# A change to a kernel

A Trainium2 kernel in raw Bass. Each change is traced through the code before it is run; then its result is given, and at the end why.

## The inputs

The reference program's inputs, by name, type and shape:

~~~text
x: float32 [6250, 64]
src: int32 [200000]
dst: int32 [200000]
edge_attr_8: float32 [200000, 8]
edge_attr_9: float32 [200000, 9]
L0_gnn_W_in: float32 [64, 64]
L0_gnn_b_in: float32 [64]
L0_gnn_W_l: float32 [3, 64, 128]
L0_gnn_b_l: float32 [3, 64]
L0_gnn_gamma_l: float32 [3, 64]
L0_gnn_beta_l: float32 [3, 64]
L1_gnn_W1: float32 [81, 128]
L1_gnn_b1: float32 [128]
L1_gnn_W2: float32 [128, 128]
L1_gnn_b2: float32 [128]
L1_gnn_W3: float32 [128, 64]
L1_gnn_b3: float32 [64]
L1_gnn_U1: float32 [128, 128]
L1_gnn_ub1: float32 [128]
L1_gnn_ln1_g: float32 [128]
L1_gnn_ln1_b: float32 [128]
L1_gnn_U2: float32 [128, 64]
L1_gnn_ub2: float32 [64]
L1_gnn_ln2_g: float32 [64]
L1_gnn_ln2_b: float32 [64]
L1_gnn_G: float32 [128, 64]
L1_gnn_gb: float32 [64]
~~~

## The kernel

This version passes the check below. Parts that the changes do not touch are left out, as marked.

~~~python
from contextlib import ExitStack
import concourse.bass as bass
from concourse import mybir
F32 = mybir.dt.float32
BF16 = mybir.dt.bfloat16
FP16 = mybir.dt.float16
I32 = mybir.dt.int32
U32 = mybir.dt.uint32
ALU = mybir.AluOpType
ACT = mybir.ActivationFunctionType
AX = mybir.AxisListType
P = 128
N_NODES, D, HID = 6250, 64, 128
N_EDGES, N_ATTR, LAYERS = 200000, 17, 3
J = -(-N_NODES // P)
# ... lines 16 to 20 left out
SLOTS = 4
# ... lines 22 to 36 left out
ET = EPAD // P
WD = 6
WB = -(-P // WD)
LAST_WD = (P - (WB - 2) * WD) // 2
BLOCKS = 5
WQ = BLOCKS * WB
WG = -(-J // BLOCKS)
NW = WQ * WG
WT = 2
WE = WT * P
GE = 8
EROWS = EPAD // GE - P // GE + 1
WCOLS = WD * J
# ... lines 50 to 63 stand in the diff
READ_AT = 16
RING = 4
BODIES = J // RING
LGROUPS = BODIES + 1
PARTS = 3
FIRST_COLS = PARTS * (D + 1)
HALVES = (0, (J + 1) // 2), ((J + 1) // 2, J)
MAX_RANGE = 40.0
NORM_MAX = 8.0
LN_EPS = 1e-5
SUM_EPS = 1e-30
LEAST_SUM = 1e-18
END_GROUPS = [(0, 7), (7, 7), (14, 7), (21, 7), (28, 7), (35, 7), (42, 4), (46, 3)]
# ... lines 77 to 94 left out
def build(nc, x_in, dst_in, prev_in, first_in, src_in, rows_in, attr_in, w_in, v_in, out):
    with ExitStack() as ctx:
        def sb(name, shape, dt=F32):
            return ctx.enter_context(nc.sbuf_tensor(name, shape, dt))
# ... lines 99 to 107 left out
        count_d = nc.dram_tensor("count_d", (J, P, J * P), FP16).ap()
        weights = sb("weights", [P, W_TOTAL])
        rowvec = sb("rowvec", [P, V_TOTAL])
        ident = sb("ident", [P, P])
        neg_ident = sb("neg_ident", [D, D])
        ones = sb("ones", [P, P])
        shift = sb("shift", [P, P])
        wrap = sb("wrap", [P, P])
        upto = sb("upto", [P, P])
        src_all = sb("src_all", [P, ET + SLOTS * TB], I32)
        xres = sb("xres", [P, J, D])
        hbuf = sb("hbuf", [P, J, D])
        ybuf = sb("ybuf", [P, J, D])
        wide = sb("wide", [P, J, P])
        ends = sb("ends", [P, J, P])
        mean, var, rstd, end_tile, end_f, start_f, has, degree = (sb(n, [P, J]) for n in (
            "mean", "var", "rstd", "end_tile", "end_f", "start_f", "has", "degree"))
        end_idx = sb("end_idx", [P, J], I32)
        stage = sb("stage", [P, 2, GT, P])
        stageT = sb("stageT", [P, 2, GT * P])
        idx = sb("idx", [P, SLOTS, TB], I32)
        m_idx = sb("m_idx", [P, LOOP, TB], I32)
        win_no, win_base = sb("win_no", [P, WG], I32), sb("win_base", [P, WG])
        lane_i, lane_f, step_22, lane_block = sb("lane_i", [P, 1], I32), sb("lane_f", [P, 1]), sb("step_22", [P, BLOCKS - 1], I32), sb("lane_block", [P, 8])
        win_last, win_tile, win_edge, win_after = (sb(n, [P, WG]) for n in ("win_last", "win_tile", "win_edge", "win_after"))
        win_int = sb("win_int", [P, WG], I32)
# ... lines 134 to 140 stand in the diff
        extreme = sb("extreme", [P, 2 * D])
        w3T = extreme[0:D, :]
        diag = sb("diag", [P, 2 * D])
        bound = sb("bound", [P, LAYERS * D])
        peak = sb("peak", [P, 4])
        shift_c = sb("shift_c", [P, D])
        use_counts = sb("use_counts", [P, 1], I32)
        arena = sb("arena", [P, 20368])
        def carve(at, n, parts=P):
            return arena[0:parts, at:at + n]
        rows = carve(0, BODY).rearrange("p (k t f) -> p k t f", k=SLOTS, t=TB)
        outrow = carve(2048, BODY).rearrange("p (k t f) -> p k t f", k=SLOTS, t=TB)
        segmask = carve(4096, BODY).rearrange("p (k e) -> p k e", k=SLOTS)
        scan = carve(6144, BODY + 1)
        top = carve(8208, BODY + 1, D)
        bufA = carve(10272, BODY).rearrange("p (k e) -> p k e", k=SLOTS)
        bufB = carve(12320, BODY).rearrange("p (k e) -> p k e", k=SLOTS)
        attrT = carve(14368, BODY, N_ATTR).rearrange("p (k e) -> p k e", k=SLOTS)
        slots_at = 0
        def ring(n, parts=P):
            nonlocal slots_at
            slots_at += n * BE
            return carve(slots_at - n * BE, n * BE, parts).rearrange("p (k e) -> p k e", k=n)
# ... lines 164 to 166 left out
        m_out = carve(slots_at, OUT_RING * TB * ROW).rearrange("p (k t f) -> p k t f", k=OUT_RING, t=TB)
        of_h, of_rows = (carve(n * J * ROW, J * ROW).rearrange("p (j f) -> p j f", j=J) for n in range(2))
        hT = wide[0:D + 2, :, :].rearrange("p j f -> p (j f)")
        drop_l, keep_l, dst_l, prev_l = (carve(n * ET, ET) for n in range(4))
        dst_l, prev_l = dst_l.bitcast(I32), prev_l.bitcast(I32)
        first_squares = carve(4 * ET, J * D).rearrange("p (j d) -> p j d", j=J)
        WIN_AT = 4 * ET + J * D
        win_rows = carve(WIN_AT, WG * P, WQ).bitcast(I32).rearrange("p (c e) -> p c e", c=WG)
        win_upto = carve(WIN_AT + WG * P, WG * P, WQ).rearrange("p (c e) -> p c e", c=WG)
        iota_i = carve(WIN_AT + 2 * WG * P, WCOLS).bitcast(I32)
        key_hi = [carve(4 * ET + n * WE, WE, WQ).bitcast(I32).rearrange("p (i e) -> p i e", i=WT) for n in range(2)]
        firsts = carve(16416, ET).bitcast(I32)
        win_edges = wide[0:WQ, :, :].rearrange("p j f -> p (j f)")[:, 0:2 * WG * WE].bitcast(I32)
        win_dst, win_src = (win_edges.rearrange("p (g i two e) -> p g i two e", g=WG, i=WT, two=2)[:, :, :, n, :]
                            for n in range(2))
        key_a, key_b = (ends[0:WQ, :, :].rearrange("p j f -> p (j f)")[:, n * WG * WE:(n + 1) * WG * WE]
                        .rearrange("p (g i e) -> p g i e", g=WG, i=WT) for n in range(2))
# ... lines 184 to 198 stand in the diff
        first_sums = wide[:, :, 0:D + 1]
        over_wide = wide[:, :, :].rearrange("p j f -> p (j f)")
        parts = [flat.bitcast(BF16).rearrange("p (a c) -> p a c", a=J)
                 for flat in (carve(at, J * PARTS * D // 2), over_wide[:, 0:J * PARTS * D // 2])]
        last_shift = diag[:, 0:D]
        ps = ctx.enter_context(nc.psum_tensor("ps", [P, 8, 512], F32))
        xT = [ps[:, k, :] for k in range(SLOTS)]
        back = [ps[:, SLOTS + k, :] for k in range(SLOTS)]
        m_in, m_term, m_back = ([ps[:, b + k, :] for k in range(n)] for b, n in ((0, 2), (2, TERM_RING), (2 + TERM_RING, 2)))
        def W(name):
            a, r, c = W_COLS[name]
            return weights[0:r, a:a + c]
        def V(name, a=0, n=None):
            s, c = V_COLS[name]
            return rowvec[:, s + a:s + a + (c if n is None else n)]
# ... lines 214 to 232 left out
        hot_ready, win_counted, block_part, block_free, bank_free = (sem(n) for n in (
            "hot_ready", "win_counted", "block_part", "block_free", "bank_free"))
        src_hot_ready, act_hot_ready, square_ready = (sem(n) for n in ("src_hot_ready", "act_hot_ready", "square_ready"))
        block_stored = [sem(f"block_stored{r}") for r in range(2)]
        block_loaded = [sem(f"block_loaded{r}") for r in range(RING)]
        exp_in, exp_done, rest_ready, part_done, parts_ready, block_used, sums_read = (sem(n) for n in (
            "exp_in", "exp_done", "rest_ready", "part_done", "parts_ready", "block_used", "sums_read"))
# ... lines 240 to 244 left out
        either = iter([hot_ready, win_counted, block_part, block_free, bank_free, src_hot_ready, act_hot_ready, square_ready,
# ... lines 246 to 302 left out
        def tiles(k):
            return (0, 1) if isinstance(k, int) and k == 0 else (RING * k - RING + 1, RING)
        def of_tiles(t, k):
            a, n = tiles(k)
            return t[:, bass.ds(a, n)] if len(t.shape) == 2 else t[:, bass.ds(a, n), :]
        def late_block(l, k, b):
            first = (l - 1) * J + (0 if isinstance(k, int) and k == 0 else b - RING + 1)
# ... lines 310 to 321 left out
        def _(sp):
# ... lines 323 to 341 left out
            def store_rows(e, c, i):
                for k in range(SLOTS):
                    sp.wait_ge(e.out_ready, SLOTS * c + k + 1 + SLOTS)
                    sp.dma_start(edge_rows[bass.ds(i * BODY + k * BE, BE), :].rearrange("(t p) f -> p t f", p=P),
# ... lines 346 to 348 left out
            def by_edges():
# ... lines 350 to 355 left out
                with sp.Fori(0, LAYERS) as l:
                    with sp.Fori(0, NB) as i:
                        c = l * NB + i
                        for k in range(SLOTS):
                            sp.wait_ge(e0.fall_done, SLOTS * c + k + 1)
                            sp.dma_start(segmask[0:D, k, :],
                                         drop_d[:, bass.ds((i + 1) * BODY + k * BE, BE)].partition_broadcast(D))\
# ... lines 363 to 368 left out
                with sp.Fori(0, NG) as g:
                    sp.wait_ge(node_used, G_TABLE + g + 3)
                    sp.dma_start(p_rows[:, bass.ds(g * GT, GT), :], wide[:, bass.ds(g * GT, GT), :]).then_inc(p_stored, DMA)
                load_hT(NG)
            def by_counts():
                def store_block(j, r, n):
                    sp.wait_ge(block_part, PAIRS * (j + 1))
                    sp.dma_start(count_d[bass.ds(j, 1), :, :].rearrange("o p c -> (o p) c"),
# ... lines 377 to 383 left out
                def load_block(l, k, b):
                    r, n, i = late_block(l, k, b)
                    sp.wait_ge(block_used, max(J + RING, J + i + 1) if isinstance(i, int) else J + i + 1)
                    sp.dma_start(blocks[r].rearrange("p a d -> p (a d)"),
                                 count_d[bass.ds(i - (l - 1) * J, 1), :, :].rearrange("o p c -> (o p) c"))\
# ... lines 389 to 408 left out
            def load_mask(s, k):
                sp.dma_start(m_mask[:, k, :], keep_d[:, bass.ds(s * BE, BE)].partition_broadcast(P))\
                  .then_inc(e1.mask_loaded[k], DMA)
            def load_attr(s, k):
                sp.dma_start(m_attr[:, k, :], attr_in[:, bass.ds(s * BE, BE)]).then_inc(e1.attr_loaded[k], DMA)
# ... lines 414 to 429 left out
            def store_rows_of(s, k):
                sp.wait_ge(e1.out_ready, 2 * (s + 1))
                sp.dma_start(scan_rows[bass.ds(s * BE, BE), :].rearrange("(t p) f -> p t f", p=P), m_out[:, k, :, :])\
                  .then_inc(e1.stored[k], DMA)
            def move_slot(s, k):
                late = not isinstance(s, int)
# ... lines 436 to 452 left out
            for i, (a, n) in enumerate(END_GROUPS):
# ... lines 454 to 457 left out
        def _(pool):
            for t in (ident, neg_ident, shift, wrap):
                pool.memset(t[:, :], 0.0).then_inc(consts, 1)
            for t in (ones, upto):
# ... lines 462 to 465 left out
            pool.iota(step_22[:, :], [[WB, BLOCKS - 1]], base=WB, channel_multiplier=0).then_inc(ids_ready, 1)
            pool.iota(step_i[:, :], [[P // GE, WT]], base=0, channel_multiplier=0).then_inc(ids_ready, 1)
            pool.iota(iota_i[:, :], [[1, WCOLS]], base=0, channel_multiplier=0).then_inc(ids_ready, 1)
# ... lines 469 to 476 left out
            for c in range(WG):
                pool.indirect_dma_start(win_rows[:, c, :], None, dst_tiles,
                                        bass.IndirectOffsetOnAxis(ap=win_int[0:WQ, c:c + 1].bitcast(U32), axis=0))\
                    .then_inc(win_fetched, DMA)
            pool.wait_ge(gran_known, 1)
            for g in range(WG):
                for n in range(WT):
                    to = 2 * (g * WE + n * P)
                    pool.indirect_dma_start(win_edges[:, to:to + 2 * P], None, rows_in,
                                            bass.IndirectOffsetOnAxis(ap=gran[0:WQ, g, n:n + 1].bitcast(U32), axis=0))\
                        .then_inc(gran_fetched[g // 2], DMA)
            def gather(e, c, i, table, width):
                for k in range(SLOTS):
                    pool.wait_ge(e.xt_done, SLOTS * c + k + 1)
                    pool.tensor_copy(idx[:, k, :], src_all[:, bass.ds(i * (SLOTS * TB) + k * TB, TB)])\
# ... lines 492 to 494 left out
                    for t in range(TB):
                        pool.indirect_dma_start(rows[:, k, t, 0:width], None, table,
                                                bass.IndirectOffsetOnAxis(ap=idx[:, k, t:t + 1].bitcast(U32), axis=0))\
                            .then_inc(e.gathered[k // 2], DMA)
            def fetch_end(j, fetched):
                pool.indirect_dma_start(ends[:, j, :], None, edge_rows,
                                        bass.IndirectOffsetOnAxis(ap=end_idx[:, j:j + 1].bitcast(U32), axis=0))\
# ... lines 502 to 505 left out
            with pool.If_eq(counts, 0):
                pool.wait_ge(tile_known, 1)
                for j in range(J):
                    pool.indirect_dma_start(wide[:, j, :].bitcast(I32), None, dst_tiles,
                                            bass.IndirectOffsetOnAxis(ap=end_idx[:, j:j + 1].bitcast(U32), axis=0))\
# ... lines 511 to 525 left out
            def gather_rows(i, k, tiles_of):
# ... lines 527 to 530 left out
                for t in range(tiles_of):
                    pool.indirect_dma_start(m_rows[:, k, t, :], None, p_tab,
                                            bass.IndirectOffsetOnAxis(ap=m_idx[:, k, t:t + 1].bitcast(U32), axis=0))\
# ... lines 534 to 541 left out
            for i, (a, n) in enumerate(END_GROUPS):
                for j in range(a, a + n):
                    pool.indirect_dma_start(of_rows[:, j, :], None, scan_rows,
                                            bass.IndirectOffsetOnAxis(ap=end_idx[:, j:j + 1].bitcast(U32), axis=0))\
                        .then_inc(rows_fetched[i], DMA)
        @block.tensor
        def _(pe):
# ... lines 549 to 556 left out
            def multiply(n, s, width, products, slots):
                pe.wait_ge(node_copied, n + 3)
                pe.wait_ge(node_used, n + 3 - slots)
                bank = 4 + 2 * s if slots == 2 else 4
                for w, cols in products:
                    per = 512 // cols
                    for t in range(GT):
                        last = pe.matmul(ps[:, bank + t // per, (t % per) * cols:(t % per + 1) * cols],
                                         stageT[0:width, s, t * P:(t + 1) * P], w, start=True, stop=True)
                    bank += 2
# ... lines 567 to 591 left out
            for g in range(WG):
# ... lines 593 to 595 left out
                for n, key in enumerate((key_a, key_b)):
                    for i in range(WT):
                        last = pe.transpose(ps[:, 4 + 2 * (g % 2) + n, i * WQ:(i + 1) * WQ], key[:, g, i, :], ident[0:WQ, 0:WQ])
# ... lines 599 to 602 left out
            pe.matmul(ps[:, 1, 0:P], ones[:, :], diag[:, :], start=True, stop=True).then_inc(ext_spread, 1)
            pe.matmul(ps[:, 2, 0:1], ones[:, :], peak[:, 3:4], start=True, stop=True).then_inc(ext_spread, 1)
            def layer_product(l):
                node_phase(l * NG + G_LAYER, 2 * D, [(weights[:, bass.ds(l * D + W_COLS["w_l"][0], D)], D)])
            def by_edges():
# ... lines 608 to 614 left out
                with pe.Fori(0, LAYERS) as l:
                    with pe.Fori(0, NB) as i:
# ... lines 617 to 630 left out
                        for k in range(SLOTS):
# ... lines 632 to 634 left out
                            for t in range(TB):
                                o = k * BE + t * P + 1
                                pe.transpose(back[k][:, t * P:t * P + D], top[:, o:o + P], ident[0:D, 0:D])
                                last = pe.transpose(back[k][:, t * P + D:(t + 1) * P], scan[0:D, o:o + P], ident[0:D, 0:D])
                            last.then_inc(e0.back_done, 1)
                    layer_product(l)
                node_phase(G_TABLE, D, [(W("W1x"), HID)], turned=D + 2)
                pe.wait_ge(node_used, G_TABLE + NG + 2)
                pe.sem_inc(node_turned, G_AFTER - G_TABLE - NG)
                pe.sem_inc(node_product, G_AFTER - G_TABLE - NG)
            def by_counts():
                def block_sums(block, bank, rhs, a0=0, a1=J):
                    for a in range(a0, a1):
                        last = pe.matmul(ps[:, bank, 0:rhs.shape[2]], blocks[block][:, a, :], rhs[:, a, :],
                                         start=(a == 0), stop=(a == J - 1), skip_group_check=True)
                    if a1 == J:
# ... lines 651 to 667 stand in the diff
                    pe.wait_ge(block_part, PAIRS * (j + 1))
                    pe.wait_ge(sums_read, j + 1)
                def late_wait(l, k, b):
                    r, n, i = late_block(l, k, b)
                    pe.wait_ge(sums_read, max(J + 2, J + i - 1) if isinstance(i, int) else J + i - 1)
                    pe.wait_ge(block_loaded[r], DMA * n)
                def late_sums(l, k, b):
                    late_wait(l, k, b)
                    r, _, _ = late_block(l, k, b)
                    block_sums(r, r, parts[l - 1])
                def turn_tiles(l, k):
                    n = G_TILES + (l - 1) * LGROUPS + k
                    pe.wait_ge(node_staged, n + 1)
# ... lines 681 to 693 left out
                def turn_table(k):
                    pe.wait_ge(table_staged, k + 1)
                    if not isinstance(k, int) or k > 0:
# ... lines 697 to 701 left out
                def multiply_table(k):
                    pe.wait_ge(table_copied, k + 1)
                    if not isinstance(k, int) or k > 0:
# ... lines 705 to 709 left out
                def body(l, k, begun=0):
                    late = l == LAYERS - 1 and not (isinstance(k, int) and k == 1)
# ... lines 712 to 738 left out
                def open_layer(l, cut):
                    firsts = [(0, 0)] + [(1, b) for b in range(RING - 1)]
                    pe.wait_ge(parts_ready, PARTS + 2 * l + BODIES - 1)
                    for n, (k, b) in enumerate(firsts):
# ... lines 743 to 752 left out
                pe.sem_inc(win_counted, WSLOTS)
                for k in range(WB):
                    count_window(0, k)
                pe.wait_ge(parts_ready, 2 + PARTS)
                with pe.Fori(0, J // 2) as i:
                    for r in range(2):
                        j = 2 * i + r
                        for k in range(WB):
# ... lines 761 to 763 left out
                            if k in SUMS_AT:
                                n = SUMS_AT.index(k)
# ... lines 766 to 770 left out
                pe.matmul(ps[:, 3, 0:J], ones[:, :], degree[:, :], start=True, stop=True).then_inc(ends_summed, 1)
# ... lines 772 to 795 left out
            def hidden_in(s, k, lap, tiles_of=TB):
                x = m_in[k % 2]
                pe.wait_ge(e1.attr_loaded[k % ATTR_RING], DMA * ((LOOP // ATTR_RING) * lap + k // ATTR_RING + 1))
                if not isinstance(lap, int) or s >= 2:
# ... lines 800 to 867 left out
            for i, (a, n) in enumerate(END_GROUPS):
# ... lines 869 to 871 left out
        def _(act):
            def copy_turned(n, s, width, **func):
                act.wait_ge(node_turned, n + 1)
                act.wait_ge(node_product, n + 1)
                act.activation(stageT[0:width, s, :], ps[0:width, 2 * s:2 * s + 2, :].rearrange("p b c -> p (b c)")[:, 0:GT * P],
                               **(func or {"func": ACT.Copy})).then_inc(node_copied, 1)
# ... lines 878 to 885 left out
            def copy_out(e, c):
                act.wait_ge(e.out_free, c + 1)
                for k in range(SLOTS):
                    act.wait_ge(e.back_done, c * SLOTS + k + 1 + SLOTS)
                    act.activation(outrow[:, k, :, :].rearrange("p t f -> p (t f)"), back[k], ACT.Copy)\
                        .then_inc(e.out_ready, 1)
            act.sem_inc(node_copied, 2)
            junk = ends[:, :, :].rearrange("p j f -> p (j f)")
            act.wait_ge(firsts_loaded, DMA)
            act.wait_ge(afters_ready, 1)
            for n, g in enumerate(range(DVE_SEARCHES, WG)):
                if n >= 4:
                    act.wait_ge(win_searched, n - 3)
                act.activation(junk[:, (n % 4) * ET:(n % 4 + 1) * ET], firsts, ACT.Sign, bias=win_after[:, g:g + 1],
                               accum_out=win_tile[:, g:g + 1]).then_inc(win_searched, 1)
            sqrt(NORM_IN)
# ... lines 902 to 910 stand in the diff
                act.activation(ends[:, :, D:P], ends[:, :, D:P], ACT.Ln).then_inc(ln_done, 1)
                node_phase(l * NG + G_LAYER, 2 * D)
                sqrt(NORM_L + l)
            def fold():
                act.wait_ge(w3_turned, 1)
                act.activation(w3T, ps[0:D, 7, 0:P], ACT.Copy).then_inc(w3_copied, 1)
            def by_edges():
                def search(j):
                    if j >= 4:
                        act.wait_ge(nodes_searched, j - 3)
                    act.activation(junk[:, (j % 4) * ET:(j % 4 + 1) * ET], firsts, ACT.Sign, bias=after_node[:, j:j + 1],
                                   accum_out=sign_sum[:, j:j + 1]).then_inc(nodes_searched, 1)
# ... lines 923 to 940 left out
                for g in range(NG):
                    if g >= 1:
                        act.wait_ge(hT_stored, g * DMA)
                    copy_turned(G_TABLE + g, g % 2, D + 2, func=ACT.Relu)
                    act.wait_ge(node_copied, G_TABLE + g + 3)
                    act.dma_start(hT_d[:, g * GT * P:(g + 1) * GT * P], stageT[0:D + 2, g % 2, :]).then_inc(hT_stored, DMA)
                act.wait_ge(node_product, G_TABLE + NG + 2)
                act.sem_inc(sd_ready, NORM_END - NORM_P - 1)
                act.sem_inc(node_copied, G_AFTER - G_TABLE - NG)
            def by_counts():
                act.sem_inc(block_free, 2)
                act.sem_inc(bank_free, PAIRS)
                def exponential(l, out):
                    for n, (a, b) in enumerate(HALVES):
                        act.wait_ge(exp_in, 2 * l + n + 1)
                        act.activation(ends[:, a:b, 0:D], ybuf[:, a:b, :], ACT.Exp)
                        act.activation(out[:, a:b, 0:D], ybuf[:, a:b, :], ACT.Exp).then_inc(exp_done, 1)
                    for n, (a, b) in enumerate(HALVES):
# ... lines 959 to 965 stand in the diff
                        two, wd = 2 + 2 * (m % 3), WD if m < PAIRS - 1 else LAST_WD
                        act.wait_ge(win_counted, WB * j + 2 * (m + 1) + WSLOTS)
                        act.activation(blocks[r][:, :, 2 * m * WD:2 * m * WD + 2 * wd].rearrange("p a (w d) -> p a w d", w=2),
                                       ps[:, two:two + 2, 0:wd * J].rearrange("p w (d a) -> p a w d", a=J), ACT.Copy)\
# ... lines 970 to 994 stand in the diff
                    act.wait_ge(floored, 2 + (l - 1) * LGROUPS + k)
                    sums = of_tiles(ends, k)[:, :, D:P]
                    act.sem_inc(alone, 1)
                    act.activation(sums, sums, ACT.Ln).then_inc(ln_done, 1)
                def copy_tiles(l, k):
                    n, cols = G_TILES + (l - 1) * LGROUPS + k, tiles(k)[1] * P
                    act.wait_ge(node_turned, n + 1)
                    act.wait_ge(node_product, n + 2)
                    act.activation(stageT[:, 0, 0:cols], ps[:, 4, 0:cols], ACT.Copy).then_inc(node_copied, 1)
                def copy_table(k):
                    cols = tiles(k)[1] * P
                    act.wait_ge(table_turned, k + 1)
                    if not isinstance(k, int) or k > 0:
                        act.wait_ge(table_product, k)
                    if not isinstance(k, int) or k > 0:
                        act.wait_ge(hT_stored, DMA * k)
                    act.activation(stageT[0:D + 2, 1, 0:cols], ps[0:D + 2, 7, 0:cols], ACT.Relu).then_inc(table_copied, 1)
                    act.wait_ge(table_copied, k + 1)
                    act.sem_inc(alone, 1)
                    act.dma_start(hT_d[:, bass.ds(tiles(k)[0] * P, cols)], stageT[0:D + 2, 1, 0:cols]).then_inc(hT_stored, DMA)
# ... lines 1015 to 1028 left out
                def tiles_part(k):
                    act.wait_ge(rest_ready, 2 * 2 + k + 1)
                    act.sem_inc(alone, 1)
                    act.activation(of_tiles(parts[1], k)[:, :, D:2 * D], of_tiles(ybuf, k), ACT.Copy).then_inc(part_done, 1)
                def body(l, k):
                    copy_tiles(l, k - 1)
                    if l == LAYERS - 1 and not (isinstance(k, int) and k == 1):
# ... lines 1036 to 1084 left out
            def second_silu(s, k):
                act.wait_ge(e1.w2_done, s + 1)
                act.activation(m_term[k % TERM_RING], m_term[k % TERM_RING], ACT.Silu, bias=W("b2")).then_inc(e1.silu2_done, 1)
            def rows_out(s, k, lap):
                for h in range(2):
                    act.wait_ge(e1.back_done, 2 * s + h + 1)
                    if h == 0 and (not isinstance(lap, int) or s >= OUT_RING):
                        act.wait_ge(e1.stored[k % OUT_RING], DMA * ((LOOP // OUT_RING) * lap + k // OUT_RING))
                    act.activation(m_out[:, k % OUT_RING, BACK_HALF * h:BACK_HALF * (h + 1), :].rearrange("p t f -> p (t f)"),
                                   m_back[h][:, 0:BACK_HALF * ROW], ACT.Copy).then_inc(e1.out_ready, 1)
# ... lines 1095 to 1114 left out
            def keep_h(q):
                act.wait_ge(h_multiplied, q + 1)
                n = min(4 * q + 4, J) - 4 * q
                if n > 2:
                    act.activation(of_h[:, 4 * q:4 * q + 4, :].rearrange("p (b t) f -> p b (t f)", b=2),
                                   ps[:, 2 * (q % 2):2 * (q % 2) + 2, 0:2 * ROW], ACT.Copy).then_inc(h_kept, 1)
                else:
                    act.activation(of_h[:, 4 * q:4 * q + n, :].rearrange("p t f -> p (t f)"),
                                   ps[:, 2 * (q % 2), 0:n * ROW], ACT.Copy).then_inc(h_kept, 1)
            def square_u(i, a, n):
                act.wait_ge(u_ready, i + 1)
                act.activation(ends[:, a:a + n, :], of_rows[:, a:a + n, 0:HID], ACT.Square).then_inc(u_squared, 1)
            def square_v(i, a, n):
                act.wait_ge(v_added, i + 1)
                act.activation(hbuf[:, a:a + n, :], ybuf[:, a:a + n, :], ACT.Square).then_inc(v_squared, 1)
            def roots(n, u, v):
                act.wait_ge(var_ready, NORM_END + n)
                for i, r, x in ((u, rstd, var), (v, start_f, mean)):
                    if i is not None:
                        at, size = END_GROUPS[i]
                        last = act.activation(r[:, at:at + size], x[:, at:at + size], ACT.Sqrt)
                last.then_inc(sd_ready, 1)
            def gates(i0, i1):
                act.wait_ge(u_ready, i1)
                a, b = END_GROUPS[i0][0], sum(END_GROUPS[i1 - 1])
                part = of_rows[:, a:b, HID:ROW]
                act.activation(part, part, ACT.Sigmoid).then_inc(gate_done, 1)
            def hidden_update(i, n):
# ... lines 1143 to 1145 left out
                act.activation(stageT[:, i % 2, 0:n * P], ps[:, 4:6, :].rearrange("p b c -> p (b c)")[:, 0:n * P], ACT.Silu,
                               scale=W("ln1_g"), bias=W("ln1_b")).then_inc(u_done, 1)
            for q in range(KEEP_UNITS):
                keep_h(q)
            for i, (a, n) in enumerate(END_GROUPS):
# ... lines 1151 to 1162 left out
        def _(dve):
# ... lines 1164 to 1170 left out
            def per_node(a, n):
                return a.unsqueeze(2).to_broadcast([P, a.shape[1], n])
            def per_feature(a, reps):
                return a.unsqueeze(1).to_broadcast([P, reps, a.shape[1]])
            def center(link, a):
# ... lines 1176 to 1179 left out
                link(dve.tensor_tensor(a, a, m.unsqueeze(2).to_broadcast([r, n, width]), ALU.subtract))
# ... lines 1181 to 1193 left out
            def group(buf, g):
                return buf[:, bass.ds(g * GT, GT), :]
            def product(bank, cols):
                return ps[:, bank:bank + 2, :].rearrange("p b c -> p (b c)")[:, 0:GT * cols]\
                    .rearrange("p (t c) -> p t c", c=cols)
            def node_phase(n0, stage_group, use_group, square=None):
# ... lines 1200 to 1202 left out
                def use(g, s):
                    dve.wait_ge(node_product, n0 + g + 3)
                    use_group(g, s).then_inc(node_used, 1)
                    if square:
# ... lines 1207 to 1210 left out
                        dve.tensor_reduce(var[:, bass.ds(g * GT, GT)], group(squared, g), AX.X, ALU.add).then_inc(squares_summed, 1)
# ... lines 1212 to 1237 left out
            link(dve.scalar_tensor_tensor(wide_by, lane_no, -float(WB), lane_f[:, :], ALU.mult, ALU.add))
            link(dve.tensor_scalar(wide_by, wide_by, float(WB - 1), float(WD - LAST_WD), ALU.is_ge, ALU.mult))
            link(dve.scalar_tensor_tensor(wide_by, lane_no, float(WB * WD - P), wide_by, ALU.mult, ALU.add))
# ... lines 1241 to 1266 left out
            to = win_edge[0:WQ, :]
            link(dve.tensor_tensor(win_upto, win_rows, win_last[0:WQ, :].unsqueeze(2).to_broadcast([WQ, WG, P]), ALU.is_le))
            link(dve.tensor_reduce(to, win_upto, AX.X, ALU.add))
            link(dve.scalar_tensor_tensor(to, win_tile[0:WQ, :], float(P), to, ALU.mult, ALU.add))
            link(dve.tensor_copy(win_int[0:WQ, :], to))
            link(dve.tensor_scalar(win_int[0:WQ, :], win_int[0:WQ, :], GE.bit_length() - 1, None, ALU.logical_shift_right))
            link(dve.tensor_copy(to, win_int[0:WQ, :]))
            link(dve.tensor_tensor(gran_f[0:WQ, :, :], to.unsqueeze(2).to_broadcast([WQ, WG, WT]),
                                   step_f[0:WQ, :].unsqueeze(1).to_broadcast([WQ, WG, WT]), ALU.add))
            dve.tensor_copy(gran[0:WQ, :, :], gran_f[0:WQ, :, :]).then_inc(gran_known, 1)
            dve.wait_ge(sd_ready, NORM_IN)
            in_link(dve.reciprocal(rstd[:, :], rstd[:, :]))
            dve.wait_ge(loaded, LOADS * DMA)
            node_phase(G_IN, lambda g, s: dve.tensor_tensor(stage[:, s, :, 0:D], group(ybuf, g),
                                                            per_node(rstd[:, bass.ds(g * GT, GT)], D), ALU.mult),
                       lambda g, s: dve.tensor_tensor(group(hbuf, g), product(4 + 2 * s, D), per_feature(V("b_in"), GT), ALU.add))
            dve.sem_inc(h_ready, 1)
            link(dve.tensor_copy(iota_s[:, :, :], iota_i[:, 0:P].unsqueeze(2).to_broadcast([P, P, HOT_COLS])))
            dve.wait_ge(edges_loaded, 2 * DMA)
            link(dve.tensor_tensor(keep_l, dst_l, prev_l, ALU.not_equal))
            dve.tensor_scalar(drop_l, keep_l, -BIG, None, ALU.mult).then_inc(masks_ready, 1)
# ... lines 1288 to 1294 stand in the diff
            by_layer = bound[:, :].rearrange("p (l d) -> p l d", l=LAYERS)
            link(dve.scalar_tensor_tensor(babs, beta, -1.0, beta, ALU.mult, ALU.max))
            link(dve.scalar_tensor_tensor(by_layer, by_layer, NORM_MAX, babs, ALU.mult, ALU.add))
            link(dve.tensor_scalar(bound[:, :], bound[:, :], 0.5, None, ALU.mult))
            link(dve.memset(peak[:, :], 0.0))
            link(dve.tensor_reduce(peak[:, 1:2], bound[:, :], AX.X, ALU.max))
            link(dve.tensor_scalar(peak[:, 1:2], peak[:, 1:2], 0.5 * MAX_RANGE, None, ALU.is_gt))
            for g in range(WG):
                dve.wait_ge(gran_fetched[g // 2], min(2, WG - g // 2 * 2) * WT * DMA)
                hi = key_hi[g % 2]
                link(dve.tensor_scalar(hi, win_src[:, g, :, :], 7, None, ALU.logical_shift_right))
                link(dve.scalar_tensor_tensor(key_a[:, g, :, :], win_dst[:, g, :, :], float(J), hi, ALU.mult, ALU.add))
                link(dve.scalar_tensor_tensor(key_b[:, g, :, :], hi, -float(P), win_src[:, g, :, :], ALU.mult, ALU.add))
                dve.tensor_scalar(key_a[:, g, :, :], key_a[:, g, :, :], win_base[0:WQ, g:g + 1], None, ALU.subtract)\
                    .then_inc(keys_ready, 1)
            last_dst = win_dst[:, :, WT - 1, P - 1:P].rearrange("p g o -> p (g o)")
            link(dve.scalar_tensor_tensor(win_edge[0:WQ, :], last_dst, -float(WD), win_last[0:WQ, :], ALU.add, ALU.is_le))
            link(dve.tensor_reduce(peak[0:WQ, 0:1], win_edge[0:WQ, :], AX.X, ALU.max))
# ... lines 1313 to 1331 left out
            def center_update():
                link = Chain(centered, center_link.n)
                for a in (W("UGx")[:, 0:HID], W("UGa")[:, 0:HID], W("U2"), V("ub2")):
                    center(link, a.unsqueeze(1))
# ... lines 1336 to 1354 left out
            link(dve.tensor_scalar(rstd[:, 1:2], ps[:, 2, 0:1], 0.0, None, ALU.is_equal))
# ... lines 1356 to 1371 left out
            def layer_tail(l):
                link = Chain(chain["l"], l * LAYER_LINKS)
                bias = rowvec[:, bass.ds(l * D + V_COLS["b_l"][0], D)]
                def stage_group(g, s):
                    dve.tensor_copy(stage[:, s, :, 0:D], group(hbuf, g))
                    return dve.tensor_tensor(stage[:, s, :, D:2 * D], group(ends, g)[:, :, 0:D],
                                             per_node(has[:, bass.ds(g * GT, GT)], D), ALU.mult)
                node_phase(l * NG + G_LAYER, stage_group,
                           lambda g, s: dve.tensor_tensor(group(ybuf, g), product(4 + 2 * s, D), per_feature(bias, GT), ALU.add),
# ... lines 1381 to 1386 left out
                for name, op in (("gamma", ALU.mult), ("beta", ALU.add)):
                    row = rowvec[:, bass.ds(l * D + V_COLS[name][0], D)]
# ... lines 1389 to 1394 left out
            def by_edges():
# ... lines 1396 to 1451 left out
                def stage_h(g, s):
                    dve.tensor_copy(stage[:, s, :, D:D + 2], group(deg_one, g))
                    return dve.tensor_tensor(stage[:, s, :, 0:D], group(ybuf, g), per_node(rstd[:, bass.ds(g * GT, GT)], D), ALU.mult)
# ... lines 1455 to 1463 left out
            def by_counts():
                def make_parts(l, out):
# ... lines 1466 to 1470 left out
                    for n, (a, b) in enumerate(HALVES):
                        dve.wait_ge(exp_done, 2 * l + n + 1)
                        dve.tensor_tensor(ybuf[:, a:b, :], ends[:, a:b, 0:D], part[0][:, a:b, :], ALU.subtract).then_inc(rest_ready, 1)
                    for n, (a, b) in enumerate(HALVES):
                        dve.wait_ge(part_done, 2 * l + n + 1)
                        dve.tensor_tensor(part[2][:, a:b, :], ybuf[:, a:b, :], part[1][:, a:b, :], ALU.subtract).then_inc(parts_ready, 1)
                def read_first_sums(j, r):
                    dve.wait_ge(block_used, j + 1 + RING)
                    dve.tensor_reduce(first_sums[:, bass.ds(j, 1), :].rearrange("p o d -> p (o d)"),
                                      ps[:, r % 2, 0:FIRST_COLS].rearrange("p (n d) -> p d n", n=PARTS), AX.X, ALU.add)\
                        .then_inc(sums_read, 1)
                def counted_ends():
# ... lines 1483 to 1486 left out
                    link(dve.tensor_tensor_scan(start_f[:, :], ones[:, 0:J], end_tile[:, :], 0.0, ALU.mult, ALU.add))
                    link(dve.tensor_tensor(end_f[:, :], end_f[:, :], start_f[:, :], ALU.add))
                    last_edges(link)
                def aggregate_first():
                    link = Chain(chain["agg"])
                    dve.wait_ge(sums_read, J + 2)
                    dve.tensor_scalar(ends[:, :, D:P], first_sums[:, :, 0:D], LEAST_SUM, None, ALU.max).then_inc(floored, 1)
                    link(dve.tensor_scalar(has[:, :], first_sums[:, :, D], 1.0, None, ALU.min))
                    dve.tensor_copy(degree[:, :], first_sums[:, :, D]).then_inc(degrees_known, 1)
                    dve.wait_ge(ln_done, 1)
                    link(dve.tensor_tensor(ends[:, :, 0:D], ends[:, :, D:P], per_feature(shift_c[:, :], J), ALU.add))
                    link(dve.scalar_tensor_tensor(shift_c[:, :], shift_c[:, :], 0.5, bound[:, 0:D], ALU.mult, ALU.add))
                    link(dve.scalar_tensor_tensor(last_shift, shift_c[:, :], 0.5, bound[:, D:2 * D], ALU.mult, ALU.add))
                    dve.sem_inc(alone, 1)
                def source_hots(j, b):
                    keys = keyT_b[:, bass.ds(WB * j + BATCH * b, BATCH), :].rearrange("p w i -> p (w i)")
# ... lines 1503 to 1524 stand in the diff
                dve.wait_ge(keys_copied, 2 * WG)
                make_parts(0, first_parts)
                dve.sem_inc(sums_read, 2)
                source_hots(0, 0)
                one_hots(0)
                one_hots(1)
                with dve.Fori(1, J // 2) as i:
                    for r in range(2):
                        one_hots(2 * i + r, r)
                one_hots(J - 1, 0)
                read_first_sums(J - 2, 1)
                read_first_sums(J - 1, 0)
                aggregate_first()
                dve.wait_ge(ends_summed, 1)
                counted_ends()
                layer_tail(0)
                make_parts(1, parts[0])
                center_update()
                shifts = (None, shift_c[:, :], last_shift)
                def read_sums(l, k, b):
                    r, _, i = late_block(l, k, b)
                    dve.wait_ge(block_used, RING + J + i + 1)
                    dve.tensor_reduce(ends[:, bass.ds(i - (l - 1) * J, 1), D:P].rearrange("p o d -> p (o d)"),
                                      ps[:, r, 0:PARTS * D].rearrange("p (n d) -> p d n", n=PARTS), AX.X, ALU.add)\
                        .then_inc(sums_read, 1)
                def floor_sums(l, k):
                    dve.wait_ge(sums_read, J + 2 + (l - 1) * J + RING * k + 1)
                    sums = of_tiles(ends, k)[:, :, D:P]
                    dve.tensor_scalar(sums, sums, LEAST_SUM, None, ALU.max).then_inc(floored, 1)
# ... lines 1554 to 1605 left out
                def stage_table(link, k):
# ... lines 1607 to 1610 left out
                    if not isinstance(k, int) or k > 0:
# ... lines 1612 to 1622 left out
                def body(link, l, k):
# ... lines 1624 to 1627 left out
                    if l == LAYERS - 1 and not (isinstance(k, int) and k == 1):
# ... lines 1629 to 1701 left out
            def next_idx(s, k):
                dve.wait_ge(e1.in_done, s + 2 + ROW_RING)
                dve.tensor_copy(m_idx[:, k:k + 2, :].rearrange("p k t -> p (k t)"),
                                src_all[:, bass.ds((s + LOOP) * TB, 2 * TB)]).then_inc(e1.idx_ready, 1)
            def scan_slot(s, k, lap):
                dve.wait_ge(e1.mask_loaded[k], DMA * (lap + 1))
                dve.wait_ge(e1.silu2_done, s + 1)
                if not isinstance(lap, int) or s >= SCAN_RING:
                    dve.wait_ge(e1.back_done, 2 * (s - SCAN_RING + 1))
                if isinstance(lap, int) and s == 0:
# ... lines 1712 to 1738 left out
            def variances(u, v):
                if v is not None:
# ... lines 1741 to 1744 left out
                if u is not None:
# ... lines 1746 to 1750 left out
            def inverses(step, u, v):
                dve.wait_ge(sd_ready, NORM_END + step)
                for i, r in ((u, rstd), (v, start_f)):
                    if i is not None:
# ... lines 1755 to 1761 left out
            def finish(i, a, n):
# ... lines 1763 to 1766 left out
                dve.wait_ge(gate_done, 1 + sum(i >= i1 for _, i1 in GATES_AT.values()))
                link(dve.tensor_tensor(v, v, of_rows[:, a:a + n, HID:ROW], ALU.mult))
                dve.tensor_tensor(xres[:, a:a + n, :], xres[:, a:a + n, :], v, ALU.add).then_inc(y_ready, 1)
            for i, (a, n) in enumerate(END_GROUPS):
# ... lines 1771 to 1790 left out
def kernel(**inputs):
# ... lines 1792 to 1818 left out
    for name, (at, r, c) in W_COLS.items():
        w[:r, at:at + c] = parts[name]
# ... lines 1821 to 1834 left out
~~~

## The check

Each version is built for the chip and then run in the instruction-level simulator with its race detector on. The run must end, and the outputs must be finite and agree with the reference within bounds. A version can fail by a data race, a semaphore race, a deadlock, NaN or inf, wrong values, a read of memory that it has not written, or a refusal by the build. The simulator fills memory that was never written with NaN and refuses most reads of bytes that still belong to an earlier tile.

## Change 1, to the kernel above

~~~diff
--- before.py
+++ after.py
@@ -50,14 +50,13 @@
 DVE_SEARCHES = 5
 WSLOTS = 4
 PAIRS = WB // 2
-ACT_AT = 11, 15, 19
-ACT_HOTS = len(ACT_AT)
 BATCH = WB // 2
 HOT_COLS = BATCH * WT
-HOT_RING = BATCH
-HOT_LEAD = HOT_RING - 2
-BATCH_LEAD = 2
-DVE_HOTS = WB * WT - ACT_HOTS
+HOT_SLOTS = (PAIRS + 1) // 2
+SLOT_OF = [u % (HOT_SLOTS - 1) if u < PAIRS - 1 else HOT_SLOTS - 1 for u in range(PAIRS)]
+BATCH_AT = BATCH // 2
+TILES = 2 * WT
+KEY_UNIT = 2.0 ** -10
 NO_DST = 1 << 20
 LAST_OF_BANK = [max(m for m in range(PAIRS) if m % 3 == n) + 1 for n in range(3)]
 SUMS_AT = range(4, 22, 2)
@@ -134,7 +133,6 @@
         gran_f, gran = sb("gran_f", [P, WG, WT]), sb("gran", [P, WG, WT], I32)
         step_i, step_f = sb("step_i", [P, WT], I32), sb("step_f", [P, WT])
         node_no, after_node, sign_sum = (sb(n, [P, J]) for n in ("node_no", "after_node", "sign_sum"))
-        iota_w = sb("iota_w", [P, WCOLS], FP16)
         zero_row = sb("zero_row", [1, ROW])
         deg_one = sb("deg_one", [P, J, 2])
         w_fold = sb("w_fold", [P, ROW])
@@ -184,15 +182,15 @@
         BLK = J * P
         at = RING * BLK // 2
         blocks = [carve(r * BLK // 2, BLK // 2).bitcast(FP16).rearrange("p (a d) -> p a d", a=J) for r in range(RING)]
-        keyT_a = carve(at, WT * NW).rearrange("p (i w) -> p i w", i=WT)
-        keyT_b = carve(at + WT * NW, WT * NW // 2).bitcast(BF16).rearrange("p (w i) -> p w i", i=WT)
-        hot_at = at + WT * NW + WT * NW // 2
-        hot_a = carve(hot_at, HOT_RING * WT * WCOLS // 2).bitcast(BF16).rearrange("p (s i c) -> p s i c", s=HOT_RING, i=WT)
+        keyT_a = carve(at, WT * NW // 2).bitcast(FP16).rearrange("p (w i) -> p w i", i=WT)
+        keyT_b = carve(at + WT * NW // 2, WT * NW // 2).bitcast(BF16).rearrange("p (w i) -> p w i", i=WT)
+        hot_at = at + WT * NW
+        hot_a = carve(hot_at, HOT_SLOTS * TILES * WCOLS // 2).bitcast(BF16).rearrange("p (s c n) -> p s c n", s=HOT_SLOTS, n=TILES)
+        iota_w = carve(20368 - TILES * WCOLS // 2, TILES * WCOLS // 2).bitcast(FP16).rearrange("p (c n) -> p c n", n=TILES)
         hot_b = [t.bitcast(BF16).rearrange("p (c n) -> p c n", n=HOT_COLS)
                  for t in (carve(2 * BLK // 2 + J * FIRST_COLS // 2 + 1, HOT_COLS * P // 2),
                            stageT[:, :, :].rearrange("p s c -> p (s c)")[:, 0:HOT_COLS * P // 2])]
         over_stage = stage[:, :, :, :].rearrange("p s t f -> p (s t f)")
-        squares = [over_stage[:, n * (WCOLS // 2):(n + 1) * (WCOLS // 2)].bitcast(BF16) for n in range(2)]
         iota_s = over_stage[:, 2 * GT * P - HOT_COLS * P // 2:2 * GT * P].bitcast(BF16).rearrange("p (c n) -> p c n", n=HOT_COLS)
         first_parts = carve(2 * BLK // 2, J * FIRST_COLS // 2 + 1).bitcast(BF16)[:, 0:J * FIRST_COLS]\
             .rearrange("p (a c) -> p a c", a=J)
@@ -651,17 +649,15 @@
                         last.then_inc(block_used, 1)
                 def count_window(j, k):
                     w = WB * j + k
-                    bank, slot, b = 2 + 2 * (k // 2 % 3) + k % 2, k % HOT_RING, k // BATCH
+                    bank, slot, b = 2 + 2 * (k // 2 % 3) + k % 2, SLOT_OF[k // 2], k // BATCH
                     if k % BATCH == 0:
                         pe.wait_ge(src_hot_ready, 2 * j + b + 1)
                     if k % 2 == 0:
                         m = k // 2
                         pe.wait_ge(bank_free, PAIRS * j + (PAIRS + m - 2 if m >= 3 else LAST_OF_BANK[m]))
-                    pe.wait_ge(hot_ready, DVE_HOTS * j + WT * (k + 1) - sum(at <= k for at in ACT_AT))
-                    if k in ACT_AT:
-                        pe.wait_ge(act_hot_ready, ACT_HOTS * j + ACT_AT.index(k) + 1)
+                        pe.wait_ge(hot_ready, PAIRS * j + m + 1)
                     for i in range(WT):
-                        last = pe.matmul(ps[:, bank, 0:WCOLS], hot_b[b][:, :, (k % BATCH) * WT + i], hot_a[:, slot, i, :],
+                        last = pe.matmul(ps[:, bank, 0:WCOLS], hot_b[b][:, :, (k % BATCH) * WT + i], hot_a[:, slot, :, (k % 2) * WT + i],
                                          start=(i == 0), stop=(i == WT - 1))
                     last.then_inc(win_counted, 1)
                 def first_sums_ready(j):
@@ -902,9 +898,9 @@
             node_phase(G_IN, D, func=ACT.Relu)
             for g in range(WG):
                 act.wait_ge(keys_turned, g + 1)
-                for n, out in enumerate((keyT_a, keyT_b.rearrange("p w i -> p i w"))):
-                    act.activation(out[:, :, g * WQ:(g + 1) * WQ],
-                                   ps[:, 4 + 2 * (g % 2) + n, 0:WT * WQ].rearrange("p (i w) -> p i w", i=WT), ACT.Copy)\
+                for n, (out, unit) in enumerate(((keyT_a, KEY_UNIT), (keyT_b, 1.0))):
+                    act.activation(out[:, g * WQ:(g + 1) * WQ, :].rearrange("p w i -> p i w"),
+                                   ps[:, 4 + 2 * (g % 2) + n, 0:WT * WQ].rearrange("p (i w) -> p i w", i=WT), ACT.Copy, scale=unit)\
                         .then_inc(keys_copied, 1)
             def layer_product(l):
                 act.wait_ge(floored, l + 1)
@@ -959,7 +955,7 @@
                         act.wait_ge(rest_ready, 2 * l + n + 1)
                         each = out.shape[2] // PARTS
                         act.activation(out[:, a:b, each:each + D], ybuf[:, a:b, :], ACT.Copy).then_inc(part_done, 1)
-                def fill_block(j, r, last=False):
+                def fill_block(j, r):
                     act.wait_ge(block_free, j + 1)
                     act.wait_ge(block_used, j + RING - 1)
                     for m in range(PAIRS):
@@ -970,25 +966,11 @@
                             .then_inc(block_part, 1)
                         act.wait_ge(block_part, PAIRS * j + m + 1)
                         act.sem_inc(bank_free, 1)
-                        ahead = 2 * m + HOT_LEAD
-                        if ahead in ACT_AT:
-                            one_hot(j, ahead)
-                def one_hot(j, k):
-                    at = ACT_AT.index(k)
-                    n = ACT_HOTS * j + at
-                    act.wait_ge(win_counted, WB * j + k + 1 - HOT_RING + WSLOTS)
-                    if at == 0:
-                        act.wait_ge(act_hot_ready, n)
-                    act.activation(squares[at % 2], iota_w[:, :], ACT.Square, scale=-1.0,
-                                   bias=keyT_a[:, WT - 1, bass.ds(WB * j + k, 1)]).then_inc(square_ready, 1)
-                    act.wait_ge(square_ready, n + 1)
-                    act.activation(hot_a[:, k % HOT_RING, WT - 1, :], squares[at % 2], ACT.Relu, scale=-1.0, bias=ones[:, 0:1])\
-                        .then_inc(act_hot_ready, 1)
                 exponential(0, first_parts)
                 with act.Fori(0, J // 2) as i:
                     for r in range(2):
                         fill_block(2 * i + r, r)
-                fill_block(J - 1, 0, last=True)
+                fill_block(J - 1, 0)
                 layer_product(0)
                 exponential(1, parts[0])
                 def log(l, k):
@@ -1288,7 +1270,7 @@
             dve.wait_ge(masks_ready, 1)
             dve.tensor_scalar(keep_l, keep_l, -1.0, 1.0, ALU.mult, ALU.add).then_inc(masks_ready, 1)
             link(dve.tensor_scalar(win_base[:, :], win_base[:, :], float(J), None, ALU.mult))
-            link(dve.tensor_copy(iota_w[:, :], iota_i[:, :]))
+            link(dve.tensor_scalar(iota_w[:, :, :], iota_i[:, :].unsqueeze(2).to_broadcast([P, WCOLS, TILES]), KEY_UNIT, None, ALU.mult))
             link(dve.scalar_tensor_tensor(bound[:, :], V("gamma"), -1.0, V("gamma"), ALU.mult, ALU.max))
             babs = ybuf[:, 0:LAYERS, :]
             beta = V("beta").rearrange("p (l d) -> p l d", l=LAYERS)
@@ -1503,22 +1485,24 @@
                     dve.tensor_tensor(hot_b[b], iota_s[:, :, :], keys.unsqueeze(1).to_broadcast([P, P, HOT_COLS]),
                                       ALU.is_equal).then_inc(src_hot_ready, 1)
                 def one_hots(j, sums=None):
-                    for k in range(WB):
-                        w, slot = WB * j + k, k % HOT_RING
-                        if k % 2 == 0 and not (isinstance(w, int) and w + 2 <= HOT_RING):
-                            dve.wait_ge(win_counted, w + 2 - HOT_RING + WSLOTS)
-                        if k == BATCH - BATCH_LEAD:
+                    for u in range(PAIRS):
+                        same = [v for v in range(PAIRS) if SLOT_OF[v] == SLOT_OF[u]]
+                        back = u - max(v for v in same if v < u) if u > min(same) else u + PAIRS - max(same)
+                        if u > min(same) or not isinstance(j, int) or j > 0:
+                            dve.wait_ge(win_counted, WB * j + 2 * (u - back + 1) + WSLOTS)
+                        if u == BATCH_AT:
                             if not isinstance(j, int) or j > 0:
                                 dve.wait_ge(win_counted, WB * j + WSLOTS)
                             source_hots(j, 1)
-                        if k == WB - BATCH_LEAD:
-                            dve.wait_ge(win_counted, WB * j + BATCH + WSLOTS)
-                            source_hots(j + 1, 0)
-                        if k == READ_AT and sums is not None:
+                        if u == READ_AT // 2 and sums is not None:
                             read_first_sums(j - 2, sums)
-                        for t in range(WT - (k in ACT_AT)):
-                            dve.tensor_scalar(hot_a[:, slot, t, :], iota_w[:, :], keyT_a[:, t, bass.ds(w, 1)], None, ALU.is_equal)\
-                                .then_inc(hot_ready, 1)
+                        pair_hots(j, u)
+                    dve.wait_ge(win_counted, WB * j + BATCH + WSLOTS)
+                    source_hots(j + 1, 0)
+                def pair_hots(j, u):
+                    keys = keyT_a[:, bass.ds(WB * j + 2 * u, 2), :].rearrange("p w i -> p (w i)")
+                    dve.tensor_tensor(hot_a[:, SLOT_OF[u], :, :], iota_w[:, :, :],
+                                      keys.unsqueeze(1).to_broadcast([P, WCOLS, TILES]), ALU.is_equal).then_inc(hot_ready, 1)
                 dve.wait_ge(masks_stored, 6 * DMA)
                 for n in range(PARTS):
                     dve.memset(first_parts[:, :, n * (D + 1) + D], float(n == 0)).then_inc(parts_ready, 1)
~~~

### Trace

1. The hunks, in diff order.
 - Constants: the ACT_* and HOT_RING names go. HOT_SLOTS, SLOT_OF, BATCH_AT, TILES and KEY_UNIT come in.
 - `iota_w` loses its own SBUF tensor.
 - Arena: `keyT_a` becomes FP16 `[p,w,i]`, `keyT_b` and `hot_a` move, `iota_w` goes to the arena's end, `squares` goes.
 - PE `count_window`: new slot, one `hot_ready` wait per pair, strided moving operand.
 - ACT: the key copy is scaled by 2^-10. `one_hot` and its waits on `act_hot_ready`, `square_ready` and `win_counted` go.
 - DVE: `iota_w` is built as `[P,294,4]` times 2^-10.
 - DVE `one_hots`: one `tensor_tensor` per pair, new waits, and `source_hots(j + 1, 0)` after all pairs.

2. Constants. J = 49, WB = 22, WD = 6, LAST_WD = 4, WQ = 110, WG = 10, NW = 1100, WCOLS = 294, PAIRS = 11, BATCH = 11, HOT_COLS = 22, HOT_SLOTS = 6. SLOT_OF is 0,1,2,3,4,0,1,2,3,4,5. BLK = 6272.

3. Arena words. `at` = 12544. `keyT_a` is 12544..13644, `keyT_b` 13644..14744, `hot_a` 14744 + 6*4*294/2 = 3528, so up to 18272. `iota_w` has 588 words at 19780..20368. These do not overlap. `iota_i` starts at 4*ET + 3136 + 2560; with an ET near 1568 that is 11968..12262, below the keys. `firsts` at 16416 lies under `hot_a`, but ACT's window searches of it come before ACT's key copies in program order. DVE waits `keys_copied, 2 * WG` before the hots. SBUF use shrinks.

4. Is anything else live at 19780..20368? The edge phase's rings may reach there, and lines 164 to 166 and their preload waits are left out. The last read of `iota_w` is `pair_hots(48, 10)`, which precedes PE's last windows through `hot_ready`. No printed line touches those words in that time.

5. Key values. Column numbers 0..293 times 2^-10 need at most 9 significant bits and an exponent of at least -10, so FP16 holds them exactly. Key 294 and the integers up to 2048 are exact too. Larger ones round to something at or above 2048, never into the window, and negative keys stay negative. A destination of NO_DST gives 2^20*49/1024 = 50176, below 65504, so there is no inf. `keyT_b` keeps scale 1.0. The Trainium skill gives ACTIVATE as func(scale*in + bias), so the scale is legal. Equality is exact.

6. Shapes. ACT writes `out[:, g*WQ:(g+1)*WQ, :]` seen as `p i w`, [P,2,110], matching PSUM `(i w)`. `pair_hots` takes keys [P,2,2] flattened to 4 with n = (k%2)*2 + i, broadcast to [P,294,4]. PE reads `hot_a[:, slot, :, (k % 2) * WT + i]`, [P,294], the same n. Both DVE inputs are in SBUF and start at partition 0. Operands agree.

7. `hot_ready`. DVE adds 1 per pair. PE at even k waits 11j + m + 1. Block 0 pair 0 waits 1, block 2 pair 5 waits 28, block 48 pair 10 waits 539 = 11*49. The odd window reads the same pair's slot, already covered.

8. Slot reuse. `win_counted` starts with 4.
 - u = 5..9: back = 5. For u = 5 the wait is 22j + 6, windows 0 and 1 of block j done, the last readers of slot 0.
 - u = 0..4: back = 6. For j = 1, u = 0 the wait is 22 - 10 + 4 = 16, so 12 windows are done, ending with pair 5 of block 0.
 - u = 10: back = 11, wait 22j + 4, all of block j-1.
 - j = 0 skips only first uses.
All three close.

9. `hot_b`. Pair 5 holds window 10 (b = 0) and window 11 (b = 1). `source_hots(j, 1)` at u == 5 waits 22j + 4, so block j-1 has finished reading `hot_b[1]`. `source_hots(j + 1, 0)` waits 22j + 15, so windows 0..10 of block j are done. `src_hot_ready` runs 1, 2, 3 and so on, as PE's 2j + b + 1 expects.

10. Deadlock? DVE at u = 5 needs pair 0 of block j counted. PE needs `hot_ready` 11j + 1, already given, and `src_hot_ready` 2j + 1, given at the end of `one_hots(j - 1)`. `read_first_sums(j - 2)` at u == 8 follows a wait for pair 3 of block j. PE's sum starts ask `sums_read >= j + 1`, which with the 2 initial counts is the read of block j-2. No printed cycle appears. The calls in lines 761 to 770 are left out, but the read sits near its old place. ACT's `fill_block` only loses the hot work, and no printed wait still needs the removed counts.

11. Does the last call of `source_hots(j + 1, 0)` hurt? For j = 48 it is `source_hots(49, 0)`. Its keys are columns 1078..1089 of 1100, in bounds. It writes `hot_b[0]`, arena words 2*3136 + 4777 + 1 = 11050 up to 12458. `blocks[3]` is `carve(3 * 3136, 3136)`, words 9408..12544. So this dead batch writes inside `blocks[3]`.

12. Who writes `blocks[3]` next? SP `load_block` does `sp.wait_ge(block_used, max(J + RING, J + i + 1) ...)`, 53 for i = 0..3, then DMAs count_d into `blocks[r]`. `open_layer` has the firsts (0,0),(1,0),(1,1),(1,2), tiles 0..3, using the four ring members. The exact r is in left-out lines, but a four-block ring has to include 3. `read_first_sums` shows `block_used` at j + 1 + RING when block j is summed, so 53 means block 48 is summed.

13. Does 53 imply that DVE's last batch is done? PE's last sums need `sums_read >= 49`, thus 47 reads, the last being of block 46. DVE issues that in `one_hots(48)` at u = 8. PE's last window pair needs `hot_ready >= 539`, signalled by `pair_hots(48, 10)`. The new code issues `source_hots(49, 0)` after that instruction. Its own increment brings `src_hot_ready` to 99, while PE's largest wait is 2*48 + 1 + 1 = 98. Nothing printed waits for it.

14. The old order: the same batch was issued at `k == WB - BATCH_LEAD` = 20, before the hots of windows 20 and 21. DVE is strict FIFO, so their `hot_ready` covered it, and PE's last windows, `block_part`, the sums and `block_used` carried that order to SP. The move to the end removes this chain.

15. Could another edge replace it? DVE's later increments (`sums_read` for blocks 47 and 48, `floored`) are not in the printed wait of `load_block`. The printed wait of `store_block` is on `block_part`, from ACT. SP's calls in lines 389 to 408 are left out and may hold a further wait, but the `max(J + RING, ...)` looks like the release for the whole counting phase. In time the DVE write likely ends before PE's 49 matmuls and the DMA. A race detector judges by order, though, and two unordered writers of words 11050..12458 are a data race.

16. Weighing. Values, slots, counts, space and operands close. The one open fault is the dead `source_hots(49, 0)` write into `hot_b[0]` against the SP load of `blocks[3]`. It does not spoil results, since a late load overwrites it, so the detector would be first to report. The forecast is a data race, with some doubt from the left-out SP lines.

Verdict before the run: it fails with a data race (chance of passing: 40 in 100).

### Result

The version failed with a data race.

~~~text
RaceCondition: Single-core race (core 0)
WRITE(arena) without proper synchronization with prior op WRITE(arena) which is DVE instruction #824, but this WRITE is only synchronized with DVE instructions through #823. The current op is SDMA packets on HWDGE queue of SP (qSPDynamicHW) engines 0,1,2,3,4,5,6,7,8,9,10,11,12,13,14,15 (#66 on engine 0).
Prior Instruction I-7493 : DVE TensorTensor wait:S[win_counted]>=1071 out=[dt.bfloat16@arena_set+22100:[[40736, 128], [1, 2816]]] in=[dt.bfloat16@stage_set+768:[[3584, 128], [1, 2816]], dt.bfloat16@arena_set+29444:[[40736, 128], [0, 128], [1, 22]]] op=AluOpType.is_equal  update:S[src_hot_ready]++1
Current Instruction I-130 :  SP DMACopy wait:S[block_used]>=53 out=[dt.float16@arena_set+18816:[[40736, 128], [1, 6272]]] in=[dt.float16@count_d_set+2408448:[[6272, 128], [1, 6272]]] queue=qSPDynamicHW mode=Copy oob_is_err=True cce_op=AluOpType.bypass single_packet=False ant_dge_precooked=True  update:S[block_loaded3]+=16
~~~

## Trying a fix

Steps 11 to 15 found it. DVE #824 is `source_hots(49, 0)`: 1071 = 22*48 + 11 + 4, and 22100 BF16 elements are word 11050, inside `blocks[3]`. SP's wait for 53 covers DVE only through #823, `pair_hots(48, 10)`. Block 49 does not exist, so the batch must go.

~~~diff
--- before.py
+++ after.py
@@ -1498,6 +1498,7 @@
                             read_first_sums(j - 2, sums)
                         pair_hots(j, u)
-                    dve.wait_ge(win_counted, WB * j + BATCH + WSLOTS)
-                    source_hots(j + 1, 0)
+                    if not isinstance(j, int) or j < J - 1:
+                        dve.wait_ge(win_counted, WB * j + BATCH + WSLOTS)
+                        source_hots(j + 1, 0)
                 def pair_hots(j, u):
                     keys = keyT_a[:, bass.ds(WB * j + 2 * u, 2), :].rearrange("p w i -> p (w i)")
~~~

Blocks 0 to 47 still prepare their successor; the loop's last j is 47, and only the literal call for 48 skips it. `src_hot_ready` ends at 98, exactly PE's largest wait. The last writer of `hot_b[0]` is then `source_hots(48, 0)`, which PE waits for before its sums release SP. The remaining risk is a second fault later, likely at the new `iota_w` words 19780 to 20368, where left-out ring loads may write, or a left-out user of the count 99. Chance of passing: 77 in 100.

The patched version passed the check.

The pass confirms that nothing needed the dropped batch or a `src_hot_ready` count of 99; it shows no fault from the new place of `iota_w`, though the forecast's ring loads there were a guess at left-out lines. The patch cures the fault: the useless write is gone and no order is added, though the patched version was not run on a chip. It gives up no part of the change, and no other printed place needs mending.

## Why change 1 failed

Two engines that write the same bytes need a semaphore chain from the first write to the second. The Trainium skill's architecture overview says that the engines synchronize only through semaphores. Before the change, the hots of windows 20 and 21 came after the surplus batch, and PE waited for them.

On a chip the order is equally absent, and a late DVE write would corrupt block 3. PE's remaining work before the load makes that unlikely (likely, not run).

The trace in hindsight. The forecast was right, and for the real cause. Steps 11 to 14 decided it, and their numbers hold when recounted.

False, step 16: "It does not spoil results, since a late load overwrites it". Nothing orders the two, so a batch landing after the load would leave its values in `blocks[3]`.

Steps 12 and 15 rested on left-out lines for r and for further SP waits. The message settles both: block 3 is loaded there, and no other wait covers the batch. The pass of the patched version settles the doubts of steps 4 and 10 about the left-out rings and calls, for the check only.

To carry over. When a prefetch for the next trip moves to the end of a loop body, follow the last trip's surplus write: find which increment that someone waits for, its own or a later one, covers it, and who next reads or writes the overlaid bytes.
